# A change to a kernel

A Trainium2 kernel in raw Bass. Each change is traced through the code before it is run; then its result is given, and at the end why.

## The inputs

From the reference program:

~~~python
kernel_name = 'mk_flamingo_gated_d2_seqx_r8_eb2b2c'
~~~

The reference program's inputs, by name, type and shape:

~~~text
x: float32 [32, 128, 128]
ctx_1024: float32 [32, 77, 128]
mask_SxS2_bk1: bool [128, 77]
g_xattn: float32 [2]
g_ffn: float32 [2]
L0_xattn_w_q: float32 [128, 128]
L0_xattn_w_k: float32 [128, 128]
L0_xattn_w_v: float32 [128, 128]
L0_ffn_Wg: float32 [128, 8]
L0_ffn_W1: float32 [8, 128, 256]
L0_ffn_b1: float32 [8, 256]
L0_ffn_W2: float32 [8, 256, 128]
L0_ffn_b2: float32 [8, 128]
L1_xattn_wq: float32 [128, 128]
L1_xattn_bq: float32 [128]
L1_xattn_wk: float32 [128, 128]
L1_xattn_bk: float32 [128]
L1_xattn_wv: float32 [128, 128]
L1_xattn_bv: float32 [128]
L1_xattn_wo: float32 [128, 128]
L1_xattn_bo: float32 [128]
L1_ffn_W_gate_router: float32 [128, 8]
L1_ffn_expert_bias: float32 [8]
L1_ffn_Wg: float32 [8, 128, 96]
L1_ffn_Wu: float32 [8, 128, 96]
L1_ffn_Wd: float32 [8, 96, 128]
L1_ffn_Wg_s: float32 [128, 96]
L1_ffn_Wu_s: float32 [128, 96]
L1_ffn_Wd_s: float32 [96, 128]
~~~

## The kernel

This version passes the check below. Parts that the changes do not touch are left out, as marked.

~~~python
from contextlib import ExitStack
import concourse.bass as bass
from concourse import mybir
F32 = mybir.dt.float32
F32R = mybir.dt.float32r
BF16 = mybir.dt.bfloat16
F16 = mybir.dt.float16
U8 = mybir.dt.uint8
ALU = mybir.AluOpType
ACT = mybir.ActivationFunctionType
AX = mybir.AxisListType
P = 128
# ... lines 13 to 38 left out
    def at(self, n, k):
        return n * self.c + k if self.i is None else self.i * (2 * n) + (n * self.c + k)
# ... lines 41 to 71 left out
    def __call__(self, ins, wait=None):
# ... lines 73 to 89 left out
def flamingo_kernel(nc, x, ctxT, mask, gates, ident_in, rank_in, weights, wq0, wk0, wv0T,
# ... lines 91 to 101 left out
    with ctx:
        psum = ctx.enter_context(nc.psum_tensor("psum", [P, 8, 512], F32))
        bank = [psum[:, i, :] for i in range(8)]
# ... lines 105 to 119 left out
        w_m0 = sb("w_m0", [P, P])
        w_wv0 = sb("w_wv0", [P, P])
# ... lines 122 to 176 left out
        first = [
            (w_wq0[:], wq0), (w_wk0[:], wk0), (w_wv0[:], wv0T), (gate_in[:], gates), (ident[:], ident_in),
# ... lines 179 to 195 left out
        class LayerNorm:
            def __init__(self, name, t_bank, bufs, to_split=True, dst=None):
                self.bank, self.bufs, self.split, self.dst = t_bank, bufs, to_split, dst
# ... lines 199 to 202 left out
                self.hi_done = sem(f"{name}_high_done")
# ... lines 204 to 208 left out
            def dve_stats(self, v, g):
                st, m, _, _, _ = self.bufs
# ... lines 211 to 218 left out
            def pool_rstd(self, q, g):
                _, m, ve, rs, _ = self.bufs
# ... lines 221 to 225 left out
            def pool_shift(self, q, g, nm):
                _, m, _, rs, _ = self.bufs
# ... lines 228 to 232 left out
            def act_norm(self, a, g, nm):
                _, _, _, rs, xo = self.bufs
# ... lines 235 to 240 left out
            def dve_norm(self, v, g):
                _, m, _, rs, xo = self.bufs
# ... lines 243 to 248 left out
            def pool_norm(self, q, g):
                _, m, _, rs, xo = self.bufs
# ... lines 251 to 257 left out
            def pe_transpose(self, pe, g):
                xo = self.bufs[4]
                pe.wait_ge(self.xn_ready, g.at(1, 1))
                for t in range(TG):
                    ins = pe.transpose(self.bank[:, t * P:(t + 1) * P], xo[:, g.parity, t, :], ident[:])
                ins.then_inc(self.t_ready, 1)
            def act_high(self, a, g):
                a.wait_ge(self.t_ready, g.at(1, 1))
                if self.split:
                    o = xh[:, g.cols(1), :]
                    a.activation(o, self.bank.rearrange("p (a c) -> p a c", a=1), ACT.Copy).then_inc(self.hi_done, 1)
                else:
                    a.activation(self.dst[:, g.parity, :], self.bank, ACT.Copy).then_inc(self.hi_done, 1)
            def dve_low(self, v, g):
                v.wait_ge(self.hi_done, g.at(1, 1))
                v.tensor_tensor(xl[:, g.cols(1), :], self.bank.rearrange("p (a c) -> p a c", a=1),
# ... lines 274 to 321 left out
        def act_setup(a):
# ... lines 323 to 325 left out
            a.activation(w_m0[:], bank[0][:, 0:P], ACT.Copy).then_inc(s_m0e, 1)
            a.wait_ge(s_dvec, 1)
        act_parts.append(act_setup)
        def pe_setup(pe):
            pe.wait_ge(s_first, 16 * len(first))
            pe.matmul(bank[0][:, 0:P], w_wk0[:], w_wq0[:], start=True, stop=True).then_inc(s_m0, 1)
# ... lines 332 to 372 left out
            pt=sb("a_pt", [S2, 2, GT]))
        A = with_a
        a_ctx = [sem("a_ctx_loaded0"), sem("a_ctx_loaded1")]
        a_k_ready, a_v_ready = sem("a_keys_ready"), sem("a_values_ready")
        a_k_done, a_v_done = sem("a_keys_copied"), sem("a_values_copied")
        a_s_ready, a_sub = sem("a_scores_ready"), sem("a_scores_shifted")
        a_exp = sem("a_exp_done")
        a_pt_ready, a_pt_done = sem("a_probs_transposed"), sem("a_probs_copied")
        a_o_ready, a_res = sem("a_out_ready"), sem("a_residual_done")
        a_ch1, a_ch2 = sem("a_chain_max"), sem("a_chain_sum")
        a_rg = sem("a_inverse_ready")
        ln0 = LayerNorm("a_ln0", bank[0], (stats0, mv0, vpe0, rstd0, xn0), to_split=False, dst=A["xt"])
        ln1 = LayerNorm("a_ln1", bank[6], (stats, mv, vpe, rstd, xn))
        lg0 = RouterLogits("a_router", ln1, wg0h, wg0l, bank[7], bank[7])
        nm0, nm1 = sb("a_nm0", [P, 2, TG]), sb("a_nm1", [P, 2, TG])
        def sp_a(sp):
            for g in range(NG):
                if g >= 2:
                    sp.wait_ge(a_v_ready, g - 1)
                sp.dma_start(ctxg[:, g % 2, :], ctxT[:, g * GK:(g + 1) * GK]).then_inc(a_ctx[g % 2], 16)
                if g + 1 < NG:
                    if g >= 1:
                        sp.wait_ge(ln0.stats_ready, g)
                    sp_x(sp, g + 1)
                if g == 2:
                    for dst, src in small:
                        sp.dma_start(dst, src).then_inc(s_small, 16)
                if g >= 2:
                    sp.wait_ge(s_split, g - 1)
                sp.dma_start(stage[:, g % 2, :], weights[:, g * WPIECE:(g + 1) * WPIECE]).then_inc(s_dma[g % 2], 16)
        sp_parts.append(sp_a)
        def pool_a(q):
            def step(a, m, t, u):
                if a:
                    ln0.pool_rstd(q, a)
                    ln0.pool_shift(q, a, nm0)
                if t:
                    ln1.pool_rstd(q, t)
                    ln1.pool_shift(q, t, nm1)
                if a:
                    pool_split(q, a)
            pipeline4(q, step)
        pool_parts.append(pool_a)
        def pe_a(pe):
            def scores(m):
                p = m.parity
                pe.wait_ge(ln0.hi_done, m.at(1, 1))
                pe.wait_ge(a_k_done, m.at(1, 1))
                if not (m.i is None and m.c == 0):
                    pe.wait_ge(a_sub, m.at(1, 0))
                for b in range(TG):
                    ins = pe.matmul(bank[3][:, b * SK:(b + 1) * SK], A["xt"][:, p, b * P:(b + 1) * P],
                                    A["k0"][:, p, b * SK:(b + 1) * SK], start=True, stop=True)
                ins.then_inc(a_s_ready, 1)
            def keys_values(a):
                p = a.parity
                pe.wait_ge(a_ctx[p], a.pair(16, 16))
                if not (a.i is None and a.c == 0):
                    pe.wait_ge(a_k_done, a.at(1, 0))
                    pe.wait_ge(a_v_done, a.at(1, 0))
                pe.matmul(bank[1][:, 0:GK], w_m0[:], ctxg[:, p, :], start=True, stop=True).then_inc(a_k_ready, 1)
                for b in range(TG):
                    ins = pe.matmul(bank[2][0:S2, b * P:(b + 1) * P], ctxg[:, p, b * SK:b * SK + S2],
                                    w_wv0[:], start=True, stop=True)
                ins.then_inc(a_v_ready, 1)
            def probs(m):
                p = m.parity
                pe.wait_ge(a_exp, m.at(1, 1))
                if not (m.i is None and m.c == 0):
                    pe.wait_ge(a_pt_done, m.at(1, 0))
                for b in range(TG):
                    ins = pe.transpose(bank[4][0:S2, b * P:(b + 1) * P], A["pr"][:, p, b, :], ident[:])
                ins.then_inc(a_pt_ready, 1)
            def outs(m):
                p = m.parity
                pe.wait_ge(a_pt_done, m.at(1, 1))
                pe.wait_ge(a_v_done, m.at(1, 1))
                if not (m.i is None and m.c == 0):
                    pe.wait_ge(a_res, m.at(1, 0))
                for b in range(TG):
# ... lines 453 to 458 stand in the diff
                if u:
                    if u.i is None and u.c == 0:
                        pe.wait_ge(s_split, 1)
                    else:
                        pe.wait_ge(lg0.lg_copied, u.at(1, 0))
                    lg0.pe_product(pe, u)
                if a:
                    ln0.pe_transpose(pe, a)
                    keys_values(a)
# ... lines 468 to 476 stand in the diff
        def act_a(a_):
            def step(a, m, t, u):
                if a:
                    ln0.act_norm(a_, a, nm0)
                if u:
                    lg0.act_copy(a_, u)
                    if not t:
                        Route(0, HEAD, rt_tail).act_ratio(a_)
                if a:
                    ln0.act_high(a_, a)
                if m:
                    p = m.parity
                    a_.wait_ge(a_sub, m.at(1, 1))
                    a_.activation(A["pr"][:, p, :, :], A["sm"][:, p, :, :], ACT.Exp,
                                  bias=zero_col[:, 0:1], scale=float(D) ** -0.5).then_inc(a_exp, 1)
                if t:
                    ln1.act_norm(a_, t, nm1)
                if a:
                    a_.wait_ge(a_k_ready, a.at(1, 1))
                    a_.activation(A["k0"][:, a.parity, :], bank[1][:, 0:GK], ACT.Copy).then_inc(a_k_done, 1)
                    a_.wait_ge(a_v_ready, a.at(1, 1))
                    a_.activation(A["v0"][:, a.parity, :], bank[2][0:S2, :], ACT.Copy).then_inc(a_v_done, 1)
                if t:
                    ln1.act_high(a_, t)
                if m:
                    a_.wait_ge(a_pt_ready, m.at(1, 1))
                    a_.activation(A["pt"][:, m.parity, :], bank[4][0:S2, :], ACT.Copy).then_inc(a_pt_done, 1)
                if a:
                    act_split(a_, a)
            pipeline4(a_, step)
        act_parts.append(act_a)
        def dve_a(v):
            route = Route(0, HEAD, route_buffers(stage[:].rearrange("p a c -> p (a c)")))
            def residual(t):
                p = t.parity
                v.wait_ge(a_o_ready, t.at(1, 1))
                for b in range(TG):
                    ins = v.scalar_tensor_tensor(
                        out=x_all[:, t.tile(b), :], in0=bank[5][:, b * P:(b + 1) * P].rearrange("p (a c) -> p a c", a=1),
                        scalar=A["rg"][:, p, b:b + 1], in1=x_all[:, t.tile(b), :], op0=ALU.mult, op1=ALU.add)
                ins.then_inc(a_res, 1)
                wait_apart(v, a_res, t.at(1, 1))
            def shift(m):
                p = m.parity
                v.wait_ge(a_s_ready, m.at(1, 1))
                s = bank[3][:, 0:GK].rearrange("p (b k) -> p b k", b=TG)[:, :, 0:S2]
                link = Link(v, a_ch1, m, 1)
                link(v.tensor_reduce(A["mx"][:, p, :], s, AX.X, ALU.max))
                v.tensor_tensor(A["sm"][:, p, :, :], s,
                                A["mx"][:, p, :].unsqueeze(2).broadcast_to([P, TG, S2]), ALU.subtract).then_inc(a_sub, 1)
            def sums(m):
                p = m.parity
                v.wait_ge(a_exp, m.at(1, 1))
                link = Link(v, a_ch2, m, 2)
                link(v.tensor_reduce(A["rs"][:, p, :], A["pr"][:, p, :, :], AX.X, ALU.add))
                link(v.reciprocal(A["ri"][:, p, :], A["rs"][:, p, :]))
                if m.i is None and m.c == 0:
                    v.wait_ge(s_tanh, 1)
                v.tensor_scalar(A["rg"][:, p, :], A["ri"][:, p, :], tg[:, 0:1], None, ALU.mult).then_inc(a_rg, 1)
                v.wait_ge(a_rg, m.at(1, 1))
            def step(a, m, t, u):
                if a:
                    wait_apart(v, s_x[a.parity], a.pair(16, 16))
                    ln0.dve_stats(v, a)
                if t:
                    residual(t)
                    ln1.dve_stats(v, t)
                if m:
                    shift(m)
                if u:
                    lg0.dve_copy(v, u)
                if t and not m:
                    v.wait_ge(s_split, NG)
                    v.wait_ge(s_small, 16 * len(small))
                    v.wait_ge(lg0.lg_copied, NG - 1)
                    route.first(v)
                if m:
                    sums(m)
                if t:
                    ln1.dve_low(v, t)
# ... lines 557 to 647 left out
        class ExpertPass:
            def __init__(self, name, n, y):
# ... lines 650 to 658 left out
                self.hi_done = sem(f"{name}_hidden_high")
# ... lines 660 to 686 left out
            def act_high(self, a_, g, k):
# ... lines 688 to 690 left out
                a_.activation(*self.high(q), ACT.Copy).then_inc(self.hi_done, 1)
            def dve_low(self, v, g, k):
                self.before(v, self.hi_done, g, k, 0)
# ... lines 694 to 709 left out
        Z, SBC, Y, MISC = [bank[0:2], bank[2:4]], [bank[4], bank[5]], bank[6], bank[7]
# ... lines 711 to 899 left out
        M1, PV, OB = bank[6], bank[4], bank[7]
# ... lines 901 to 903 left out
        def prep_bank(a, u):
            return bank[(0, 1, 0)[u]] if a.i is None and a.c == 0 else bank[5]
        ln3 = LayerNorm("c_ln", M1, (stats, mv, vpe, rstd, xn))
        lg1 = RouterLogits("c_router", ln3, wg1h, wg1l, M1, M1)
        def before(eng, s, n, g, k, back=0, wait=None):
# ... lines 909 to 959 left out
        def pe_c(pe, early_only=False):
            def prepare(a, u):
# ... lines 962 to 966 left out
                else:
                    if o is bank[5]:
# ... lines 969 to 978 left out
            def scores(m, h):
# ... lines 980 to 985 left out
                for k in range(2):
                    c = (h % 2) * 2 + k
                    o = bank[k][:, 0:GK]
# ... lines 989 to 992 left out
            def transpose(g, q):
# ... lines 994 to 996 left out
                for j in range(HQ):
                    ins = pe.transpose(bank[2 + q % 2][0:S2, j * P:(j + 1) * P],
# ... lines 999 to 1077 left out
        def act_c(a_, early_only=False):
# ... lines 1079 to 1092 left out
            def copy(g, q):
                before(a_, t1_ready, NQ, g, q)
                before(a_, pv_used, NHALF, g, q // 2, 2)
                a_.activation(pt[:, q % NC4, :], bank[2 + q % 2][0:S2, :], ACT.Copy).then_inc(pt_done, 1)
# ... lines 1097 to 1379 left out
        def _(sp):
# ... lines 1381 to 1383 left out
        def _(q):
# ... lines 1385 to 1387 left out
        def _(a):
# ... lines 1389 to 1391 left out
        def _(v):
# ... lines 1393 to 1395 left out
        def _(pe):
# ... lines 1397 to 1462 left out
~~~

## The check

Each version is built for the chip and then run in the instruction-level simulator with its race detector on. The run must end, and the outputs must be finite and agree with the reference within bounds. A version can fail by a data race, a semaphore race, a deadlock, NaN or inf, wrong values, a read of memory that it has not written, or a refusal by the build. The simulator fills memory that was never written with NaN and refuses most reads of bytes that still belong to an earlier tile. The race detector takes semaphore waits and drains, with what follows from them, as order. Queue order serves between TensorE's matmuls and transposes, except in the row-tile case below; on another engine it does not order a compute instruction's write after an earlier compute instruction's read, whatever the distance. It also counts as data races, when nothing orders them, two engines on one PSUM bank and 32-partition quadrant, reads included; two matmuls from different row tiles of one tiling mode into one bank and quadrant; and two Pool instructions in which different Q7 cores both read or both write the same 16 partitions, the cores being counted from each operand's start partition. A wait on an engine's compute instruction covers its earlier compute instructions. Most reads of SBUF or PSUM bytes last written under another tensor's name are refused, padding included.

## Change 1, to the kernel above

~~~diff
--- before.py
+++ after.py
@@ -453,6 +453,9 @@
                     ins = pe.matmul(bank[5][:, b * P:(b + 1) * P], A["pt"][:, p, b * P:(b + 1) * P],
                                     A["v0"][:, p, b * P:(b + 1) * P], start=True, stop=True)
                 ins.then_inc(a_o_ready, 1)
+            def keep_busy(n):
+                for _ in range(n):
+                    pe.matmul(bank[1][:, 3 * P:4 * P], w_m0[:], w_wv0[:], start=True, stop=True)
             def step(a, m, t, u):
                 if m:
                     scores(m)
@@ -468,9 +471,12 @@
                 if u:
                     lg0.pe_transpose(pe, u)
                 if t:
+                    keep_busy(4)
                     ln1.pe_transpose(pe, t)
                 if m:
+                    keep_busy(4)
                     probs(m)
+                    keep_busy(4)
                     outs(m)
             pipeline4(pe, step)
         pe_parts.append(pe_a)
~~~

### Trace

1. Hunk 1 adds `keep_busy(n)`: n matmuls into `bank[1][:, 3 * P:4 * P]` (columns 384 to 511, all four quadrants), stationary `w_m0`, moving `w_wv0`, `start=True, stop=True`, with no wait and no increment. Hunk 2 calls it with 4 before `ln1.pe_transpose(pe, t)`, with 4 before `probs(m)`, and with 4 before `outs(m)`. Touched: bank 1, `w_m0`, `w_wv0`. No semaphore, tag or count changes.

2. Operands. `w_m0` and `w_wv0` are `[P, P]` SBUF tensors; `keys_values` uses `w_m0` as stationary and `w_wv0` as moving, so both roles are already used at these types. The output is 128 columns inside one 2 KiB bank. Nothing here is illegal for TensorE.

3. Who writes the operands before the first read? `w_wv0` comes by the `first` DMA list, and `pe_setup` waits `s_first` for `16 * len(first)`. `w_m0` is written by ScalarE with `.then_inc(s_m0e, 1)`. The PE wait on `s_m0e` is in left-out lines, but the first `keep_busy` call needs m or t, and m trails a. By then `keys_values(a)` has issued with `w_m0` on the same queue, so whatever wait it relies on is ahead. This closes.

4. Do the columns overlap live data? Keys are in `bank[1][:, 0:GK]`. `ctxg[:, p, b * SK:b * SK + S2]` over TG groups gives GK = TG * SK. The number is not printed; `bank[3][:, 0:GK]` leaves it possibly under 384. The question of overlapping columns is secondary, because the detector judges by bank and quadrant.

5. Who else touches bank 1 in this phase? ScalarE reads it in `act_a`: `a_.activation(A["k0"][:, a.parity, :], bank[1][:, 0:GK], ACT.Copy).then_inc(a_k_done, 1)`. This read covers all 128 partitions, hence all four quadrants. The Trainium skill's PSUM page says any two engines on the same bank and quadrant collide, disjoint columns included. So each `keep_busy` matmul must be ordered against that read.

6. Trace a middle step with a = g, m = g-1, t = g-2. PE order: `scores(m)`, then the u product, `ln0.pe_transpose(pe, a)`, `keys_values(a)`, then `lg0.pe_transpose` if u, `keep_busy(4)` if t, `ln1.pe_transpose`, `keep_busy(4)`, `probs(m)`, `keep_busy(4)`, `outs(m)`. The key matmul for a increments `a_k_ready` to g+1. ScalarE then waits `a_k_ready` and reads bank 1, incrementing `a_k_done` to g+1.

7. Does PE wait for that read before `keep_busy`? `keys_values(a)` waits `a_k_done` at `a.at(1, 0)` = g, which covers the previous copy only. `scores(m)` waits `a_k_done` at `m.at(1, 1)` = g, again the previous one. After `keys_values(a)` the only later waits are in `lg0.pe_transpose` (left out), `ln1.pe_transpose` on `xn_ready`, `probs` on `a_exp` for m, `outs` on `a_pt_done` and `a_v_done` for m. None of the printed ones names the copy of a before the first call.

8. Could a transitive wait cover it? ScalarE order in the step: `ln0.act_norm`, `lg0.act_copy`, `ln0.act_high(a)`, Exp for m (`a_exp`), `ln1.act_norm(t)`, then the bank 1 copy, the `v0` copy, `ln1.act_high(t)`, then the `pt` copy (`a_pt_done`). `a_exp` for m is before the copy, so `probs` waiting on it does not cover it. `a_pt_done` for m is after the copy, but its wait is inside `outs(m)`, after the third `keep_busy(4)`. The `ln1.xn_ready` wait follows the first call and reflects norm work that precedes the copy in ScalarE's order.

9. Earliest meeting. At a = 1, m = 0, t absent, `keys_values(1)` is followed by `keep_busy(4)` before `probs(0)`. ScalarE's copy of bank 1 for a = 1 waits only for `a_k_ready` 2, met by the key matmul. The four matmuls and the copy are unordered, both on bank 1 and on every quadrant. The left-out `lg0.pe_transpose` needs u, absent here, so it cannot order this trip.

10. Other places: once a has run out, the last copy is covered by `scores(m)` waiting `a_k_done` for the last m, so the tail trips are ordered in this phase. Successive PE writes are in queue order, with full-array operands, so no row-tile conflict. Values would stay right if columns are disjoint, as each group of `keep_busy` stands alone and nothing printed reads its result; `start=True` clears only bits, and the key matmul has already finished its group.

11. Weighing: the bank 1 conflict between `keep_busy` and the `A["k0"]` copy occurs on every trip with both a and m, from the second step, and no printed wait closes it. Wrong values or NaN would need overlapping columns, and come after. The forecast is a data race on PSUM bank 1.

Verdict before the run: it fails with a data race (chance of passing: 4 in 100).

### Result

The version failed with a data race.

~~~text
PsumBankConflict: PSUM bank conflict (core 0): Activation READ(psum) and the earlier PE WRITE(psum) both use PSUM bank 1, partitions 0-31, and nothing orders them: the earlier instruction is PE instruction #27 and engine Activation is only synchronized with PE instructions through #19.
Prior Instruction I-3968 :  PE Matmult out=[dt.float32@psum_set+896:[[4096, 128], [1, 128]]] in=[dt.float32@w_wv0_set:[[128, 128], [1, 128]], dt.float32@w_m0_set:[[128, 128], [1, 128]]] start_tensor_calc=True stop_tensor_calc=True tile_size=(128, 128) tile_position=(0, 0) 
Current Instruction I-572 : ACT Activation wait:S[a_keys_ready]>=2 out=[dt.float32@a_k0_set+312:[[624, 128], [1, 312]]] in=[dt.float32@psum_set+512:[[4096, 128], [1, 312]], 0, 1, 0] func=ActivationFunctionType.Copy  update:S[a_keys_copied]++1
~~~

## Trying a fix

Steps 5 to 9 found this fault. The message's matmul, offset 896 = 512 + 384, writes bank 1 columns 384 to 511; Activation, waiting `a_keys_ready` >= 2, reads 312 columns from 512. That is `A["k0"]` for a = 1, meeting `keep_busy(4)` before `probs(0)`; PE never waits for that copy.

~~~diff
--- before.py
+++ after.py
@@ -471,4 +471,6 @@
                 if u:
                     lg0.pe_transpose(pe, u)
+                if a and m:
+                    pe.wait_ge(a_k_done, a.at(1, 1))
                 if t:
                     keep_busy(4)
~~~

One wait ahead of all three calls orders them after the copy of a; the next copy waits `a_k_ready`, incremented later on PE. Trips without a are covered by `scores(m)`. ScalarE reaches the copy needing only the scores, transposes and keys already issued, so no cycle shows in printed lines. The next `a_k_done` increment follows this wait. The remaining risk lies in left-out waits of the layer norms and splits, or a later reuse of bank 1 or the weights. Chance of passing: 88 in 100.

The patched version passed the check.

The patched version passed, so the new wait closes the reported conflict without a deadlock; it was not run on a chip. The patch cures the fault and keeps all three calls, but gives up overlap of the fillers with the `k0` copy. "PE never waits for that copy" is false: the next `scores` does. So is "needing only": `Exp` also needs VectorE's `a_sub`. The cycle argument left layer-norm and split waits unseen.

## Why change 1 failed

Two engines may not be in one PSUM bank and 32-partition quadrant unordered, even at disjoint columns; the check's rules and the PSUM page both say so. Before the change, the only bank 1 writes printed for this phase were the key matmuls, and `keys_values` held each after the first behind the previous copy with `pe.wait_ge(a_k_done, a.at(1, 0))`.

A chip is exposed too: the PSUM page measures `PSUM_COLLISION`, status 1004 and mostly wrong reads even at disjoint columns, if the accesses coincide (not run).

The trace in hindsight. The forecast was right, by the true cause. Steps 7 to 9 decided it, and the message shows the pair of step 9.

Step 7 is false in "the only later waits": `probs` also waits `a_pt_done` at `m.at(1, 0)` and `outs` waits `a_res` at `m.at(1, 0)`. The first covers the preceding group's `pt` copy, before the copy at issue; the second stands after all three calls.

Step 10 is false for a chip in "Values would stay right if columns are disjoint": the PSUM page measures wrong reads there too. Step 11 is false for a chip in the same way, in "Wrong values or NaN would need overlapping columns".

The result settles step 4's doubt: GK is 312, below 384. Step 6's trip offsets rested on the left-out `pipeline4`; step 3 leaned on an unseen `w_m0` wait. The patched version passed with the fillers still in bank 1, which fits a missing order as the whole fault.

To carry over. When filler matmuls are added to a PSUM bank, list every ScalarE and VectorE access to the same quadrants of that bank and find the order on both sides: what makes each new matmul follow the accesses before it, and what makes the accesses after it follow the matmul. Unused columns give no protection.
